# A change to a kernel

A Trainium2 kernel in Tile for eight cores. Each change is traced through the code before it is run; then its result is given, and at the end why.

## The reference

~~~python
import numpy as np
import jax
import jax.numpy as jnp
def _softmax(x, axis=-1):
    return jax.nn.softmax(x, axis=axis)
def _gelu(x):
    return jax.nn.gelu(x, approximate=True)
def _silu(x):
    return jax.nn.silu(x)
def _sigmoid(x):
    return jax.nn.sigmoid(x)
def _layernorm(x, axis=-1, eps=1e-05):
    m = jnp.mean(x, axis=axis, keepdims=True)
    v = jnp.var(x, axis=axis, keepdims=True)
    return (x - m) / jnp.sqrt(v + eps)
def _scatter_add(tgt, idx, src, axis=0):
    return tgt.at[idx].add(src)
def _segment_sum(src, seg, n):
    return jax.ops.segment_sum(src, seg, n)
kernel_name = 'mk_seq_postln_d1_jaxref_r4_957358'
def setup_float32(seed: int=0):
    np.random.seed(seed)
    _w = jnp.asarray
    def _L0_attn_setup():
        import jax, jax.numpy as jnp
        import numpy as np
        N_HEAD = 16
        def _rope_cos_sin(T, D):
            half = D // 2
            i = jnp.arange(half, dtype=jnp.float32)
            alpha = 1.0 / 10000.0 ** (2.0 * i / D)
            ang = jnp.arange(T, dtype=jnp.float32)[:, None] * alpha
            return (jnp.cos(ang), jnp.sin(ang))
        def _apply_rope(t, cos, sin):
            half = t.shape[-1] // 2
            xr, xi = (t[..., :half], t[..., half:])
            return jnp.concatenate([xr * cos - xi * sin, xr * sin + xi * cos], axis=-1)
        key = jax.random.key(0)
        ks = jax.random.split(key, 5)
        B, T, C = (4, 512, 256)
        s = 0.02
        x = jax.random.normal(ks[0], (B, T, C), jnp.float32)
        wq = jax.random.normal(ks[1], (C, C), jnp.float32) * s
        wk = jax.random.normal(ks[2], (C, C), jnp.float32) * s
        wv = jax.random.normal(ks[3], (C, C), jnp.float32) * s
        wp = jax.random.normal(ks[4], (C, C), jnp.float32) * s
        zb = jnp.zeros((C,), jnp.float32)
        return {'x': x, 'wq': wq, 'bq': zb, 'wk': wk, 'bk': zb, 'wv': wv, 'bv': zb, 'wp': wp, 'bp': zb}
    _L0_attn_in = _L0_attn_setup()
    def _L0_ffn_setup():
        import jax, jax.numpy as jnp
        import numpy as np
        TOP_K = 8
        NUM_EXPERTS = 32
        HIDDEN = 256
        EXPERT_DIM = 128
        key = jax.random.key(0)
        k1, k2, k3, k4 = jax.random.split(key, 4)
        hidden_states = jax.random.normal(k1, (1, 512, HIDDEN), dtype=jnp.float32)
        gate_w = jax.random.normal(k2, (NUM_EXPERTS, HIDDEN), dtype=jnp.float32) * 0.02
        gate_up_w = jax.random.normal(k3, (NUM_EXPERTS, 2 * EXPERT_DIM, HIDDEN), dtype=jnp.float32) * 0.02
        down_w = jax.random.normal(k4, (NUM_EXPERTS, HIDDEN, EXPERT_DIM), dtype=jnp.float32) * 0.02
        return {'hidden_states': hidden_states, 'gate_w': gate_w, 'gate_up_w': gate_up_w, 'down_w': down_w}
    _L0_ffn_in = _L0_ffn_setup()
    _d = {'L0_attn_x': _L0_attn_in['x'], 'L0_attn_wq': _L0_attn_in['wq'], 'L0_attn_bq': _L0_attn_in['bq'], 'L0_attn_wk': _L0_attn_in['wk'], 'L0_attn_bk': _L0_attn_in['bk'], 'L0_attn_wv': _L0_attn_in['wv'], 'L0_attn_bv': _L0_attn_in['bv'], 'L0_attn_wp': _L0_attn_in['wp'], 'L0_attn_bp': _L0_attn_in['bp'], 'L0_ffn_gate_w': _L0_ffn_in['gate_w'], 'L0_ffn_gate_up_w': _L0_ffn_in['gate_up_w'], 'L0_ffn_down_w': _L0_ffn_in['down_w']}
    _x0 = _d['L0_attn_x']
    _d['L0_attn_x'] = jax.random.normal(jax.random.fold_in(jax.random.key(0), 1), (16, 512, 256), dtype=_x0.dtype)
    del _x0
    return _d
def reference_float32(L0_attn_x, L0_attn_wq, L0_attn_bq, L0_attn_wk, L0_attn_bk, L0_attn_wv, L0_attn_bv, L0_attn_wp, L0_attn_bp, L0_ffn_gate_w, L0_ffn_gate_up_w, L0_ffn_down_w):
    def _L0_attn_ref(x, wq, bq, wk, bk, wv, bv, wp, bp):
        import jax, jax.numpy as jnp
        import numpy as np
        N_HEAD = 16
        def _rope_cos_sin(T, D):
            half = D // 2
            i = jnp.arange(half, dtype=jnp.float32)
            alpha = 1.0 / 10000.0 ** (2.0 * i / D)
            ang = jnp.arange(T, dtype=jnp.float32)[:, None] * alpha
            return (jnp.cos(ang), jnp.sin(ang))
        def _apply_rope(t, cos, sin):
            half = t.shape[-1] // 2
            xr, xi = (t[..., :half], t[..., half:])
            return jnp.concatenate([xr * cos - xi * sin, xr * sin + xi * cos], axis=-1)
        B, T, C = x.shape
        H = N_HEAD
        D = C // H
        def heads(w, b):
            return (x @ w.T + b).reshape(B, T, H, D).transpose(0, 2, 1, 3)
        q, k, v = (heads(wq, bq), heads(wk, bk), heads(wv, bv))
        cos, sin = _rope_cos_sin(T, D)
        q = _apply_rope(q, cos, sin)
        k = _apply_rope(k, cos, sin)
        scale = 1.0 / np.sqrt(D).astype(np.float32)
        att = jnp.einsum('bhtd,bhsd->bhts', q, k) * scale
        causal = jnp.tril(jnp.ones((T, T), bool))
        att = jnp.where(causal, att, jnp.float32(-jnp.inf))
        att = jax.nn.softmax(att, axis=-1)
        y = jnp.einsum('bhts,bhsd->bhtd', att, v)
        y = y.transpose(0, 2, 1, 3).reshape(B, T, C)
        return y @ wp.T + bp
    def _L0_ffn_ref(hidden_states, gate_w, gate_up_w, down_w):
        import jax, jax.numpy as jnp
        import numpy as np
        TOP_K = 8
        NUM_EXPERTS = 32
        HIDDEN = 256
        EXPERT_DIM = 128
        B, S, H = hidden_states.shape
        x = hidden_states.reshape(-1, H)
        logits = x @ gate_w.T
        probs = jax.nn.softmax(logits.astype(jnp.float32), axis=-1)
        top_w, top_idx = jax.lax.top_k(probs, TOP_K)
        top_w = top_w / jnp.sum(top_w, axis=-1, keepdims=True)
        top_w = top_w.astype(x.dtype)
        comb = jnp.sum(jax.nn.one_hot(top_idx, NUM_EXPERTS, dtype=x.dtype) * top_w[..., None], axis=1)
        def body(acc, ws):
            guw, dw, w_e = ws
            gu = x @ guw.T
            g, u = jnp.split(gu, 2, axis=-1)
            y = u * jax.nn.silu(g) @ dw.T
            return (acc + y * w_e[:, None], None)
        init = jnp.zeros_like(x)
        out, _ = jax.lax.scan(body, init, (gate_up_w, down_w, comb.T))
        return out.reshape(B, S, H)
    x = L0_attn_x
    x = _layernorm(x + _L0_attn_ref(x, L0_attn_wq, L0_attn_bq, L0_attn_wk, L0_attn_bk, L0_attn_wv, L0_attn_bv, L0_attn_wp, L0_attn_bp), axis=-1)
    x = _layernorm(x + _L0_ffn_ref(x, L0_ffn_gate_w, L0_ffn_gate_up_w, L0_ffn_down_w), axis=-1)
    return x
_drawn_inputs = setup_float32
def setup_float32(seed=0):
    import zlib
    import numpy as np
    out = dict(_drawn_inputs(seed))
    spreads = {'L0_attn_bq': (0.0, 0.8),
     'L0_attn_bk': (0.0, 0.8),
     'L0_attn_bv': (0.0, 0.1),
     'L0_attn_bp': (0.0, 0.1)}
    factors = {'L0_attn_wq': 8.0,
     'L0_attn_wk': 8.0,
     'L0_attn_wv': 4.666,
     'L0_ffn_gate_w': 8.0,
     'L0_ffn_gate_up_w': 8.0,
     'L0_ffn_down_w': 8.0}
    for name, (base, spread) in spreads.items():
        noise = np.random.default_rng([zlib.crc32(name.encode()), seed]).standard_normal(out[name].shape)
        drawn = base * np.exp(spread * noise) if base else spread * noise
        out[name] = jnp.asarray(drawn.astype(out[name].dtype))
    for name, factor in factors.items():
        out[name] = (out[name] * factor).astype(out[name].dtype)
    return out
def setup_inputs():
    return {k: jnp.asarray(v).astype(jnp.bfloat16) for k, v in setup_float32(0).items()}
def reference(**inputs):
    out = reference_float32(**{k: v.astype(jnp.float32) for k, v in inputs.items()})
    return jax.tree.map(lambda v: v.astype(jnp.bfloat16), out)
~~~

## The kernel

This version passes the check below. Parts that the changes do not touch are left out, as marked.

~~~python
import numpy as np
import ml_dtypes
import concourse.bass as bass
from concourse import mybir
from concourse.kernels.custom_comms.mesh import tile_mesh_allgather_device
F32 = mybir.dt.float32
BF = mybir.dt.bfloat16
ACTF = mybir.ActivationFunctionType
ALU = mybir.AluOpType
AX = mybir.AxisListType
EPS = 1e-5
KAPPA = 0.02 * 16.0
C0 = 13.0
CAP = 64
NC = CAP // 16
Y_BUFS = 2
WARM = False
FR = 63.0 / 128.0
MAGIC = 12582912.0
F16 = mybir.dt.float16
U16 = mybir.dt.uint16
def input_shard_spec():
    return {"L0_attn_x": (("core_a", "core_b", "hbm"), None, None)}
def _tables():
    half = np.arange(8, dtype=np.float64)
    alpha = 1.0 / 10000.0 ** (2.0 * half / 16)
    ang = np.arange(512, dtype=np.float64)[None, :] * alpha[:, None]
    c, s = np.cos(ang), np.sin(ang)
    blk = np.concatenate([c, c, -s, s], 0)
    trig = np.tile(blk, (4, 1)).astype(np.float32)
    expand = np.zeros((128, 256), np.float32)
    for o in range(128):
        h, d = divmod(o, 16)
        base = (h // 4) * 128 + 32 * (h % 4)
        expand[o, base + d] = 1
        expand[o, base + 16 + (d + 8) % 16] = 1
    dq = np.zeros((128, 128), np.float32)
    dk = np.zeros((128, 128), np.float32)
    aq = np.zeros((128, 128), np.float32)
    for i in range(4):
        for d in range(16):
            for r in (d, 16 + d):
                dq[32 * i + r, 32 * i + d] = 0.25
                dk[32 * i + r, 32 * i + d] = 1
        aq[32 * i:32 * i + 32, 32 * i + 16] = -KAPPA / 16.0
    ident = np.eye(128, dtype=np.float32)
    tri = (np.arange(128)[:, None] <= np.arange(128)[None, :]).astype(np.float32)
    tristrict = (np.arange(128)[:, None] < np.arange(128)[None, :]).astype(np.float32)
    ones = np.ones((128, 128), np.float32)
    cb = np.concatenate([ident, tri, expand, dq, dk, aq, tristrict, ones], 1).astype(ml_dtypes.bfloat16)
    krow = np.zeros((128, 1), np.float32)
    krow[16::32] = 1
    p = np.arange(128)
    eoff = np.tile(np.tile(np.arange(32) * CAP + 1, 2)[None, :], (128, 1))
    mask16 = (p[:, None] // 16 == np.arange(8)[None, :])
    rsel = (p[:, None] % 16 == p[None, :] % 16)
    cf = np.concatenate([trig, krow, np.full((128, 4), -0.5), eoff, mask16, rsel], 1).astype(np.float32)
    ia = np.broadcast_to(np.arange(16)[None, :, None], (128, 16, 64)).reshape(128, -1)
    ib = np.broadcast_to(np.arange(NC)[None, :, None] - 64, (128, NC, 64)).reshape(128, -1)
    tk = np.broadcast_to(p[:, None, None] + 128 * np.arange(2)[None, :, None], (128, 2, 32)).reshape(128, -1)
    ch = np.concatenate([ia, ib, tk, rsel], 1).astype(np.float16)
    return cb, cf, ch
def kernel(tc, ins, outs):
    nc = tc.nc
    x, out = ins["L0_attn_x"], outs[0]
    cb_np, cf_np, ch_np = _tables()
    cb_d = nc.inline_tensor(cb_np, name="cb")
    cf_d = nc.inline_tensor(cf_np, name="cf")
    ch_d = nc.inline_tensor(ch_np, name="ch")
    from contextlib import ExitStack, nullcontext
    with ExitStack() as st:
        cp = st.enter_context(tc.tile_pool(name="cp", bufs=1))
        wk_ = st.enter_context(tc.tile_pool(name="wk", bufs=2))
        pp = st.enter_context(tc.tile_pool(name="pp", bufs=3))
        ps_s = st.enter_context(tc.tile_pool(name="ps_s", bufs=2, space=bass.MemoryType.PSUM))
        ps_m = st.enter_context(tc.tile_pool(name="ps_m", bufs=5, space=bass.MemoryType.PSUM))
        ps_y = st.enter_context(tc.tile_pool(name="ps_y", bufs=1, space=bass.MemoryType.PSUM))
        ps_a = ps_m
        warm = cp.tile([128, 512], BF, name="warm")
        nc.vector.memset(warm[:], 0.0)
        wact = cp.tile([128, 8], BF, name="wact")
        nc.scalar.activation(wact[:], warm[:, 0:8], ACTF.Exp)
        for i in range(14):
            ps = ps_m.tile([128, 512], F32, name="mm")
            nc.tensor.matmul(ps[:], warm[:, 0:128], warm[:], start=True, stop=True)
        xT = []
        for b in range(2):
            xT.append(cp.tile([128, 2, 512], BF, name="xT%d" % b))
            if b == 0:
                nc.sync.dma_start_transpose(xT[b][:], x[b])
        cb = cp.tile([128, cb_np.shape[1]], BF, name="cbt")
        nc.scalar.dma_start(cb[:], cb_d[:, :])
        wn = {}
        for n in ("wq", "wk"):
            wn[n] = cp.tile([128, 2, 256], BF, name=n + "n")
            nc.scalar.dma_start(wn[n][:], ins["L0_attn_" + n][:, :].rearrange("(m p) c -> p m c", p=128))
        bcol = cp.tile([128, 3, 2], BF, name="bcol")
        for i, n in enumerate(("bq", "bk", "bv")):
            nc.gpsimd.dma_start(bcol[:, i, :], ins["L0_attn_" + n][:].rearrange("(m p) -> p m", p=128))
        cf = cp.tile([128, cf_np.shape[1]], F32, name="cft")
        nc.scalar.dma_start(cf[:], cf_d[:, :])
        wT = {}
        for n in ("wv", "wp"):
            wT[n] = cp.tile([128, 2, 256], BF, name=n + "T")
            nc.sync.dma_start_transpose(wT[n][:], ins["L0_attn_" + n][:, :])
        nc.sync.dma_start_transpose(xT[1][:], x[1])
        gT = cp.tile([128, 2, 32], BF, name="gT")
        nc.sync.dma_start_transpose(gT[:], ins["L0_ffn_gate_w"][:, :])
        res = cp.tile([128, 8, 256], BF, name="res")
        X = res
        for b in range(2):
            nc.scalar.dma_start(X[:, 4 * b:4 * b + 4, :], x[b].rearrange("(t p) c -> p t c", p=128))
        bpr = cp.tile([128, 256], BF, name="bpr")
        nc.gpsimd.dma_start(bpr[:], ins["L0_attn_bp"][:].unsqueeze(0).to_broadcast([128, 256]))
        ch = cp.tile([128, ch_np.shape[1]], F16, name="cht")
        nc.scalar.dma_start(ch[:], ch_d[:, :])
        guT = cp.tile([128, 2, 8192], BF, name="guT")
        dT = cp.tile([128, 1, 8192], BF, name="dT")
        for i in range(4):
            nc.sync.dma_start_transpose(guT[:, :, i * 2048:(i + 1) * 2048], ins["L0_ffn_gate_up_w"][8 * i:8 * i + 8].rearrange("e r c -> (e r) c"))
            nc.sync.dma_start_transpose(dT[:, :, i * 2048:(i + 1) * 2048], ins["L0_ffn_down_w"][8 * i:8 * i + 8].rearrange("e r c -> (e r) c"))
        o = [0]
        def cut(t, n):
            o[0] += n
            return t[:, o[0] - n:o[0]]
        ident, tri, expand, dq, dk, aq, tris, ones = [cut(cb, n) for n in (128, 128, 256, 128, 128, 128, 128, 128)]
        o[0] = 0
        trig, krow, mhalf, eoff, mask16, rsel = [cut(cf, n) for n in (512, 1, 4, 64, 8, 128)]
        o[0] = 0
        ia, ib, tk, rep16 = [cut(ch, n) for n in (1024, NC * 64, 64, 128)]
        wext = {}
        for n in ("wq", "wk"):
            wext[n] = cp.tile([128, 2, 512], BF, name=n + "x")
            for kc in range(2):
                ps = ps_m.tile([128, 512], F32, name="mm")
                for m in range(2):
                    nc.tensor.matmul(ps[:, m * 256:(m + 1) * 256], wn[n][:, m, kc * 128:(kc + 1) * 128], expand, start=True, stop=True)
                if kc == 0:
                    nc.vector.tensor_copy(wext[n][:, kc, :], ps[:])
                else:
                    nc.scalar.copy(wext[n][:, kc, :], ps[:])
        bext = cp.tile([128, 2, 4], F32, name="bext")
        for i in range(2):
            ps = ps_m.tile([128, 4], F32, name="mm")
            for g in range(4):
                nc.tensor.matmul(ps[:, g:g + 1], expand[:, (g % 2) * 128:(g % 2) * 128 + 128], bcol[:, i, g // 2:g // 2 + 1], start=True, stop=True)
            nc.vector.tensor_copy(bext[:, i, :], ps[:])
        def make_xr():
            bps = ps_m.tile([128, 256], F32, name="mm")
            for kc in range(2):
                nc.tensor.matmul(bps[:], bcol[:, 2, kc:kc + 1].to_broadcast([128, 128]), wT["wp"][:, kc, :], start=kc == 0, stop=kc == 1)
            brow = wk_.tile([128, 256], F32, name="brow", bufs=1)
            nc.vector.tensor_tensor(brow[:], bps[:], bpr[:], ALU.add)
            nc.vector.tensor_copy(BR[0:1, :], brow[0:1, :])
            bhi = wk_.tile([128, 256], BF, name="bhi", bufs=1)
            nc.vector.tensor_copy(bhi[:], brow[:])
            nc.vector.tensor_tensor(BR[32:33, :], brow[32:33, :], bhi[32:33, :], ALU.subtract)
        RL = cp.tile([128, 8, 16], F32, name="RL")
        OV = cp.tile([128, 4], F32, name="OV")
        res2 = cp.tile([128, 528], BF, name="res2")
        BR = cp.tile([128, 256], BF, name="BR")
        nc.gpsimd.memset(BR[:], 0.0)
        z = cp.tile([128, 8, 256], BF, name="z")
        zT = [xT[b][:].rearrange("p k s -> p (k s)").rearrange("p (s k) -> p s k", k=2) for b in range(2)]
        idx1 = [cp.tile([128, 8, 34], U16, name="idx1%d" % b) for b in range(4)]
        idx2 = [cp.tile([128, 2 if b < 3 else 4, 66], U16, name="idx2%d" % b) for b in range(4)]
        for b in range(4):
            nc.gpsimd.memset(idx1[b][:], 0)
            nc.gpsimd.memset(idx2[b][:], 0)
        def ln_stats(src):
            mv = wk_.tile([128, 2], F32, name="mv")
            bs = wk_.tile([128, 6], F32, name="bs")
            nc.vector.bn_stats(bs[:], src)
            nc.vector.bn_aggr(mv[:], bs[:])
            ve = wk_.tile([128, 1], F32, name="ve")
            nc.vector.tensor_scalar(ve[:], mv[:, 1:2], EPS, None, ALU.add)
            rs = wk_.tile([128, 1], F32, name="rs")
            pows.append(nc.gpsimd.tensor_tensor(rs[:], ve[:], mhalf[:, 0:1], ALU.pow))
            return mv, rs
        def ln_apply(dst, src, mv, rs):
            nb = wk_.tile([128, 1], F32, name="nb")
            nc.vector.scalar_tensor_tensor(nb[:], mv[:, 0:1], -1.0, rs[:], ALU.mult, ALU.mult)
            nc.scalar.activation(dst, src, ACTF.Identity, scale=rs[:], bias=nb[:])
        class Urgent:
            def __init__(self, eng):
                self.eng = eng
            def __getattr__(self, name):
                fn = getattr(self.eng, name)
                def call(*a, **k):
                    with tc.high_priority():
                        return fn(*a, **k)
                return call
        hv, hs = Urgent(nc.vector), Urgent(nc.scalar)
        pows = []
        rots, vas, prepped = {}, {}, set()
        def prep(b, safe=False):
            rot = {}
            va = wk_.tile([128, 4, 16, 17], BF, name="va")
            nc.gpsimd.memset(va[:, :, :, 16:17], 1.0)
            rots[b], vas[b] = rot, va
            for i, n in enumerate(("wq", "wk")):
                rot[n] = wk_.tile([128, 4, 512], BF, name="rot" + n)
            items = [(g, i) for g in range(4) for i in range(2)]
            qts = {}
            def proj(n_):
                g, i = items[n_]
                n = ("wq", "wk")[i]
                ps = ps_m.tile([128, 512], F32, name="mm")
                for kc in range(2):
                    nc.tensor.matmul(ps[:], wext[n][:, kc, g * 128:(g + 1) * 128], xT[b][:, kc, :], start=kc == 0, stop=kc == 1)
                qts[n_] = ps
            def mix(n_):
                g, i = items[n_]
                ps = qts[n_]
                qt = wk_.tile([128, 512], BF, name="qt", bufs=3)
                nc.vector.scalar_tensor_tensor(qt[:], ps[:], bext[:, i, g:g + 1], trig, ALU.add, ALU.mult)
                sq = None
                if i == 0 and not safe:
                    sq = wk_.tile([128, 512], BF, name="sq")
                    (nc.vector if b == 0 else nc.gpsimd).tensor_tensor(sq[:], qt[:], qt[:], ALU.mult)
                qts[n_] = (qt, sq)
            def rotate(n_):
                g, i = items[n_]
                qt, sq = qts[n_]
                ps2 = ps_m.tile([128, 512], F32, name="mm")
                if i == 0:
                    nc.tensor.matmul(ps2[:], dq, qt[:], start=True, stop=safe)
                    if not safe:
                        nc.tensor.matmul(ps2[:], aq, sq[:], start=False, stop=True)
                else:
                    nc.tensor.matmul(ps2[:], dk, qt[:], start=True, stop=True)
                qts[n_] = ps2
            def evac(n_):
                g, i = items[n_]
                ps2 = qts.pop(n_)
                if i == 0:
                    nc.scalar.copy(rot["wq"][:, g, :], ps2[:])
                else:
                    nc.scalar.activation(rot["wk"][:, g, :], ps2[:], ACTF.Identity, bias=krow)
            def vproj(t):
                ps = ps_a.tile([128, 256], F32, name="mm")
                for kc in range(2):
                    nc.tensor.matmul(ps[:], xT[b][:, kc, t * 128:(t + 1) * 128], wT["wv"][:, kc, :], start=kc == 0, stop=kc == 1)
                vps[t] = ps
            def vevac(t):
                nc.scalar.copy(va[:, t, :, 0:16], vps.pop(t)[:].rearrange("p (h d) -> p h d", d=16))
            vps = {}
            for n_ in range(11):
                if 0 <= n_ - 3:
                    evac(n_ - 3)
                if 0 <= n_ - 1 < 8:
                    mix(n_ - 1)
                if n_ < 8:
                    proj(n_)
                if 0 <= n_ - 2 < 8:
                    rotate(n_ - 2)
                if n_ % 2 == 1 and n_ < 8:
                    vproj(n_ // 2)
                elif n_ % 2 == 0 and 0 < n_ <= 8:
                    vevac(n_ // 2 - 1)
                yield
            prepped.add(b)
        ready = set()
        started, attended = set(), set()
        def attention(b, safe=False):
            rot, va = rots[b], vas[b]
            units = []
            for q in range(4):
                per = {0: 8, 1: 4, 2: 2, 3: 2}[q]
                for g0 in range(0, 4, per // 2):
                    for r0 in (0, 2):
                        hs = [4 * (g0 + g) + r0 + r for r in range(2) for g in range(per // 2)]
                        units.append((q, hs, g0 == 0 and r0 == 0, g0 + per // 2 == 4 and r0 == 2))
            yps_of = {}
            turn = [0]
            pend = []
            def scores(u):
                q, hs, _, _ = u
                per = len(hs)
                nk = q + 1
                stride = 1024 // per
                half = per // 2
                turn[0] += 1
                if turn[0] % 2 and not eactive:
                    sps = [ps_m.tile([128, 512], F32, name="mm") for d in range(2)]
                else:
                    sps = [ps_s.tile([128, 512], F32, name="s") for d in range(2)]
                for d in range(2):
                    for k in range(half):
                        h = hs[d * half + k]
                        r = 32 * (h % 4)
                        for kb in range(nk):
                            o = k * stride + kb * 128
                            nc.tensor.matmul(sps[d][:, o:o + 128], rot["wk"][r:r + 32, h // 4, kb * 128:(kb + 1) * 128], rot["wq"][r:r + 32, h // 4, q * 128:(q + 1) * 128], start=True, stop=True)
                P = pp.tile([128, per, nk * 128], BF, name="P")
                for d in range(2):
                    nc.scalar.activation(P[:, d * half:(d + 1) * half, :], sps[d][:].rearrange("p (j c) -> p j c", j=half)[:, :, 0:nk * 128], ACTF.Exp, bias=-C0)
                return P
            def mask(u, P):
                q, per = u[0], len(u[1])
                nc.vector.tensor_tensor(P[:, :, q * 128:(q + 1) * 128], P[:, :, q * 128:(q + 1) * 128], tri.unsqueeze(1).to_broadcast([128, per, 128]), ALU.mult)
            def pv(u, P):
                q, hs, first, last = u
                nk = q + 1
                if first:
                    yps_of[q] = ps_y.tile([128, 16, 17], F32, name="yps")
                yps = yps_of[q]
                for j, h in enumerate(hs):
                    for kb in range(nk):
                        nc.tensor.matmul(yps[:, h, :], P[:, j, kb * 128:(kb + 1) * 128], va[:, kb, h, :], start=first and j == 0 and kb == 0, stop=kb == nk - 1, skip_group_check=True)
                if last:
                    tails.append([lambda: finish(q, yps), lambda: tail0(q), lambda: tail0b(q), lambda: tail1(q), lambda: tail1b(q), lambda: tail2(q), lambda: tail3(q), lambda: tail3b(q)])
            def finish(q, yps):
                rl = RL[:, 4 * b + q, :].unsqueeze(2)
                nc.vector.reciprocal(rl, yps[:, :, 16:17])
                ysb = wk_.tile([128, 16, 16], BF, name="ysb")
                nc.vector.tensor_tensor(ysb[:], yps[:, :, 0:16], rl.to_broadcast([128, 16, 16]), ALU.mult)
                hold[q] = ysb
            tails = []
            hold = {}
            def tail0(q):
                ysb = hold[q]
                yTp = ps_a.tile([128, 2, 128], BF, name="mm")
                for kc in range(2):
                    nc.tensor.transpose(yTp[:, kc, :], ysb[:, kc * 8:(kc + 1) * 8, :].rearrange("p h d -> p (h d)"), ident)
                hold[q] = yTp
            def tail0b(q):
                yTp = hold[q]
                yT = wk_.tile([128, 2, 128], BF, name="yT")
                nc.scalar.copy(yT[:], yTp[:])
                hold[q] = yT
            def tail1(q):
                yT = hold[q]
                pr = ps_a.tile([128, 256], F32, name="mm")
                nc.tensor.matmul(pr[:], ident, X[:, 4 * b + q, :], start=True, stop=False)
                nc.tensor.matmul(pr[:], ones, BR[:], start=False, stop=False)
                for kc in range(2):
                    nc.tensor.matmul(pr[:], yT[:, kc, :], wT["wp"][:, kc, :], start=False, stop=kc == 1)
                hold[q] = pr
            def tail1b(q):
                pr = hold[q]
                hold[q] = (pr,) + ln_stats(pr[:])
            def tail2(q):
                pr, mv, rs = hold[q]
                ln_apply(z[:, 4 * b + q, :], pr[:], mv, rs)
            def tail3(q):
                ps = ps_a.tile([128, 2, 128], BF, name="mm")
                for kc in range(2):
                    nc.tensor.transpose(ps[:, kc, :], z[:, 4 * b + q, kc * 128:(kc + 1) * 128], ident)
                hold[q] = ps
            def tail3b(q):
                ps = hold[q]
                nc.scalar.copy(zT[b][:, q * 128:(q + 1) * 128, :].rearrange("p t k -> p k t"), ps[:])
                ready.add(4 * b + q)
            def run_tail():
                run_tail_once()
                if not eactive:
                    run_tail_once()
            def run_tail_once():
                for tl in tails[:2]:
                    with tc.high_priority():
                        tl.pop(0)()
                if tails and not tails[0]:
                    tails.pop(0)
            if safe:
                for q in range(4):
                    yps = ps_y.tile([128, 16, 17], F32, name="yps")
                    nk = q + 1
                    for h in range(16):
                        r, g = 32 * (h % 4), h // 4
                        sp = ps_s.tile([128, 512], F32, name="s")
                        nc.tensor.matmul(sp[:, 0:nk * 128], rot["wq"][r:r + 32, g, q * 128:(q + 1) * 128], rot["wk"][r:r + 32, g, 0:nk * 128], start=True, stop=True)
                        nc.vector.scalar_tensor_tensor(sp[:, q * 128:nk * 128], tris, -1e30, sp[:, q * 128:nk * 128], ALU.mult, ALU.add)
                        nm = wk_.tile([128, 1], F32, name="nm")
                        nc.vector.reduce_max(nm[:], sp[:, 0:nk * 128], AX.X)
                        nc.vector.tensor_scalar(nm[:], nm[:], -1.0, None, ALU.mult)
                        P = pp.tile([128, 512], BF, name="P")
                        nc.scalar.activation(P[:, 0:nk * 128], sp[:, 0:nk * 128], ACTF.Exp, bias=nm[:])
                        pt = ps_m.tile([128, 512], BF, name="mm")
                        for kb in range(nk):
                            nc.tensor.transpose(pt[:, kb * 128:(kb + 1) * 128], P[:, kb * 128:(kb + 1) * 128], ident)
                        PT = pp.tile([128, 512], BF, name="P")
                        nc.vector.tensor_copy(PT[:, 0:nk * 128], pt[:, 0:nk * 128])
                        for kb in range(nk):
                            nc.tensor.matmul(yps[:, h, :], PT[:, kb * 128:(kb + 1) * 128], va[:, kb, h, :], start=h == 0 and kb == 0, stop=kb == nk - 1, skip_group_check=True)
                    finish(q, yps)
                    for f in (tail0, tail0b, tail1, tail1b, tail2, tail3, tail3b):
                        f(q)
                return
            pend = []
            for u in units + [None, None]:
                if pend:
                    mask(*pend[-1]) if u is not None or len(pend) == 2 else None
                if u is not None:
                    started.add(4 * b + u[0] - 1)
                    P = scores(u)
                if len(pend) == 2 or u is None:
                    pv(*pend.pop(0))
                if u is not None:
                    pend.append((u, P))
                run_tail()
                yield
            attended.add(b)
            while tails:
                run_tail()
                yield
        state = {}
        def route(u):
            b, par = u // 2, u % 2
            ps_r, rn = (ps_y, "yps") if u == 3 else (ps_m, "mm")
            st_ = state[u] = {}
            zu = zT[b][:, par * 256:(par + 1) * 256, :]
            lg = ps_r.tile([128, 2, 32], F32, name=rn)
            for t in range(2):
                for kc in range(2):
                    nc.tensor.matmul(lg[:, t, :], zu[:, t * 128:(t + 1) * 128, kc], gT[:, kc, :], start=kc == 0, stop=kc == 1)
            yield
            lgs = wk_.tile([128, 2, 32], F32, name="lgs")
            nc.scalar.copy(lgs[:], lg[:])
            yield
            t8 = wk_.tile([128, 2, 8], F32, name="t8")
            sel = wk_.tile([128, 2, 32], F32, name="sel")
            M = wk_.tile([128, 2, 32], BF, name="M")
            for t in range(2):
                nc.vector.max(t8[:, t, :], lgs[:, t, :])
            for t in range(2):
                nc.vector.match_replace(sel[:, t, :], t8[:, t, :], lgs[:, t, :], -3e38)
            nc.vector.tensor_tensor(M[:], sel[:], lgs[:], ALU.not_equal)
            ls = wk_.tile([128, 2, 32], F32, name="ls")
            nc.vector.tensor_tensor(ls[:], lgs[:], t8[:, :, 0:1].to_broadcast([128, 2, 32]), ALU.subtract)
            yield
            posp = ps_r.tile([128, 64], F32, name=rn)
            nc.tensor.matmul(posp[:], tris, M[:].rearrange("p t e -> p (t e)"), start=True, stop=True)
            ex = wk_.tile([128, 2, 32], F32, name="ex")
            nc.scalar.activation(ex[:], ls[:], ACTF.Exp)
            yield
            pos = wk_.tile([128, 64], F32, name="pos")
            nc.scalar.copy(pos[:], posp[:])
            wm = wk_.tile([128, 2, 32], F32, name="wm")
            nc.vector.tensor_tensor(wm[:], ex[:], M[:], ALU.mult)
            sm = wk_.tile([128, 2], F32, name="sm")
            nc.vector.reduce_sum(sm[:], wm[:], AX.X)
            nc.vector.reciprocal(sm[:], sm[:])
            nc.vector.tensor_tensor(wm[:], wm[:], sm[:].unsqueeze(2).to_broadcast([128, 2, 32]), ALU.mult)
            yield
            c = wk_.tile([128, 64], F32, name="c")
            Mf = M[:].rearrange("p t e -> p (t e)")
            nc.vector.tensor_scalar(c[:], pos[:], 1.0 / 16, -7.5 / 16, ALU.mult, ALU.add)
            nc.vector.tensor_scalar(c[:], c[:], MAGIC, MAGIC, ALU.add, ALU.subtract)
            rm = wk_.tile([128, 64], F16, name="rm")
            nc.vector.scalar_tensor_tensor(rm[:], c[:], -16.0, pos[:], ALU.mult, ALU.add)
            cm = wk_.tile([128, 64], F16, name="cm")
            nc.vector.scalar_tensor_tensor(cm[:], Mf, -64.0, c[:], ALU.mult, ALU.add)
            junk = wk_.tile([128, 64], F32, name="junk")
            nc.vector.scalar_tensor_tensor(junk[:], pos[:], CAP - 0.5, Mf, ALU.is_gt, ALU.mult, accum_out=OV[:, u:u + 1])
            A = wk_.tile([128, 16, 64], F16, name="A")
            nc.vector.tensor_tensor(A[:], ia.rearrange("p (r e) -> p r e", r=16), rm[:].unsqueeze(1).to_broadcast([128, 16, 64]), ALU.is_equal)
            B = wk_.tile([128, NC, 64], F16, name="B")
            nc.vector.tensor_tensor(B[:], ib.rearrange("p (r e) -> p r e", r=NC), cm[:].unsqueeze(1).to_broadcast([128, NC, 64]), ALU.is_equal)
            nc.vector.tensor_tensor(B[:], B[:], tk.unsqueeze(1).to_broadcast([128, NC, 64]), ALU.mult)
            yield
            ip = ps_r.tile([16, 32, 2, NC], F32, name=rn)
            for e in range(32):
                for t in range(2):
                    nc.tensor.matmul(ip[:, e, t, :], A[:, :, t * 32 + e], B[:, :, t * 32 + e], start=e == 0 and t == 0, stop=True, skip_group_check=True)
                if e in (10, 21):
                    yield
            key = wk_.tile([128, 2, 32], F32, name="key")
            keyf = key[:].rearrange("p t e -> p (t e)")
            nc.vector.tensor_tensor(keyf, pos[:], eoff, ALU.add)
            nc.vector.scalar_tensor_tensor(key[:], wm[:], FR, key[:], ALU.mult, ALU.add)
            nc.vector.tensor_tensor(key[:], key[:], M[:], ALU.mult)
            yield
            i16 = wk_.tile([16, 64 * NC], F16, name="i16")
            nc.scalar.copy(i16[:], ip[:].rearrange("p e t c -> p (e t c)"))
            k8 = wk_.tile([128, 2, 8], F32, name="k8")
            for t in range(2):
                nc.vector.max(k8[:, t, :], key[:, t, :])
            s8 = wk_.tile([128, 2, 8], F32, name="s8")
            nc.vector.tensor_scalar(s8[:], k8[:], MAGIC, MAGIC + 1, ALU.add, ALU.subtract)
            w8 = wk_.tile([128, 2, 8], F32, name="w8")
            nc.vector.scalar_tensor_tensor(w8[:], k8[:], -1.0, s8[:], ALU.add, ALU.subtract)
            wb = wk_.tile([128, 2, 8], BF, name="wb", bufs=4)
            nc.vector.tensor_scalar(wb[:], w8[:], 0.5 / FR, None, ALU.mult)
            nh = 1 if u < 3 else 2
            D = wk_.tile([128, nh, 16, 8], F32, name="D")
            m16 = mask16.unsqueeze(1).to_broadcast([128, 16, 8])
            def wide(a):
                return a[:].rearrange("p t j -> p (t j)").unsqueeze(2).to_broadcast([128, 16, 8])
            nc.vector.scalar_tensor_tensor(D[:, 0], wide(s8), 2047.0 if u < 3 else 1023.0, m16, ALU.min, ALU.mult)
            if u == 3:
                sh = wk_.tile([128, 2, 8], F32, name="sh", bufs=1)
                nc.vector.tensor_scalar(sh[:], s8[:], 1024.0, 0.0, ALU.subtract, ALU.max)
                nc.vector.scalar_tensor_tensor(D[:, 1], wide(sh), 1023.0, m16, ALU.min, ALU.mult)
                w2 = wk_.tile([128, 2, 2, 8], BF, name="w2", bufs=1)
                nc.vector.scalar_tensor_tensor(w2[:, 0], s8[:], 1023.5, wb[:], ALU.is_lt, ALU.mult)
                nc.vector.scalar_tensor_tensor(w2[:, 1], s8[:], 1023.5, wb[:], ALU.is_gt, ALU.mult)
                st_["w2"] = w2
            yield
            ipr = ps_r.tile([128, 64 * NC], F32, name=rn)
            nc.tensor.matmul(ipr[:], rep16[0:16, :], i16[:], start=True, stop=True)
            ip2 = ps_r.tile([128, nh * 128], F32, name=rn)
# ... lines 503 to 509 left out
        def new_y():
            return wk_.tile([128, 128 * CAP + 128], BF, name="y", bufs=Y_BUFS)
        routed, halved, done, combined, eactive = set(), set(), set(), set(), set()
        def stream_e():
            xgs, ys = {}, {}
            def gather(u, i):
                if (u, i) in xgs:
                    return
                b, par = u // 2, u % 2
                zu = zT[b][:, par * 256:(par + 1) * 256, :]
                xg = xgs[u, i] = wk_.tile([128, 516, 2], BF, name="xg", bufs=8)
                nc.gpsimd.indirect_copy(xg[:].rearrange("p s k -> p (s k)").bitcast(F32), zu.rearrange("p s k -> p (s k)").bitcast(F32), idx1[u][:, i, 0:33], i_know_this_is_slow=True)
            def gu(u, k):
                xi = xgs[u, k // 2]
                gp = ps_m.tile([128, 2, 2, 128], F32, name="mm")
# ... lines 525 to 532 left out
                th = wk_.tile([128, 2, 128], BF, name="th")
                nc.scalar.activation(th[:], gp[:, 0, :, :], ACTF.Tanh, scale=0.5)
                return gp, th
            def glu(gp, th):
                a1 = wk_.tile([128, 2, 128], BF, name="a1")
                nc.vector.scalar_tensor_tensor(a1[:], th[:], 1.0, gp[:, 0, :, :], ALU.add, ALU.mult)
                h = wk_.tile([128, 2, 128], BF, name="h", bufs=3)
                nc.vector.tensor_tensor(h[:], a1[:], gp[:, 1, :, :], ALU.mult)
                return h
            def down(u, k, h):
                if len(attended) == 2:
                    op = ps_s.tile([128, 2, 2, 2, CAP], F32, name="s")
                else:
                    op = ps_m.tile([128, 2, 2, 2, CAP], F32, name="mm")
                for m in range(2):
                    for v in range(2):
                        e = 2 * k + v
                        nc.tensor.matmul(op[:, m, :, v, :], dT[:, 0, e * 256 + m * 128:e * 256 + (m + 1) * 128], h[:, v, :].rearrange("p (t s) -> p t s", t=2), start=True, stop=True)
                return op
            def store(u, k, op):
                for t in range(2):
                    dst = ys[u][:, t, 2 * k * CAP:(2 * k + 2) * CAP, :].rearrange("p s m -> p m s")
                    nc.scalar.copy(dst, op[:, :, t, :, :].rearrange("p m v s -> p m (v s)"))
# ... lines 556 to 582 left out
        def combine(u):
# ... lines 584 to 586 left out
            def fetch(t, i):
                if i == 0:
                    ygs[t] = wk_.tile([128, 2, 516, 2], BF, name="yg")
                nc.gpsimd.indirect_copy(ygs[t][:, i].rearrange("p s k -> p (s k)").bitcast(F32), y[:, t].rearrange("p s k -> p (s k)").bitcast(F32), idx2[u][:, t, 32 * i:32 * i + 33], i_know_this_is_slow=True)
            def spread(t, i):
                wp_ = ps_a.tile([128, 512], F32, name="mm")
                for j in range(4):
                    nc.tensor.matmul(wp_[:, j * 128:(j + 1) * 128], w8[:, t, 4 * i + j:4 * i + j + 1].to_broadcast([128, 128]), ident, start=True, stop=True)
                wps[i] = wp_
            def weigh(t, i, yw):
                nc.vector.tensor_tensor(yw[:], ygs[t][:, i, 0:512, :], wps[i][:].unsqueeze(2).to_broadcast([128, 512, 2]), ALU.mult)
            fetch(0, 0)
            yield
# ... lines 600 to 602 left out
            for t in range(2):
                yw = [wk_.tile([128, 512, 2], BF, name="yw", bufs=2) for _ in range(2)]
# ... lines 605 to 616 left out
                po = ps_a.tile([128, 2, 128], F32, name="mm")
# ... lines 618 to 628 left out
        def combine_last(u):
            y, w2 = state[u]["y"], state[u]["w2"]
            po = [ps_y.tile([128, 2, 128], F32, name="yps"), ps_a.tile([128, 2, 128], F32, name="mm")]
            for t in range(2):
                nc.tensor.matmul(po[t][:].rearrange("p k c -> p (k c)"), ident, z[:, 2 * u + t, :], start=True, stop=False, skip_group_check=True)
            for h in range(2):
# ... lines 635 to 637 left out
                for t in range(2):
                    yg = wk_.tile([128, 2, 516, 2], BF, name="yg")
# ... lines 640 to 643 left out
                for t in range(2):
                    for i in range(2):
                        wp_ = ps_a.tile([128, 512], F32, name="mm")
                        for j in range(4):
                            nc.tensor.matmul(wp_[:, j * 128:(j + 1) * 128], w2[:, h, t, 4 * i + j:4 * i + j + 1].to_broadcast([128, 128]), ident, start=True, stop=True)
                        yw = wk_.tile([128, 512, 2], BF, name="yw", bufs=2)
                        nc.vector.tensor_tensor(yw[:], ygs[t][:, i, 0:512, :], wp_[:].unsqueeze(2).to_broadcast([128, 512, 2]), ALU.mult)
                        for kc in range(2):
                            for j in range(4):
# ... lines 653 to 659 left out
        every = [nc.dram_tensor("every%d" % b, [8, 128, 1024], BF) for b in range(2)]
        mine = [nc.dram_tensor("mine%d" % b, [128, 1024], BF) for b in range(2)]
        groups = [list(range(8))]
        def send(b):
            nc.sync.dma_start(mine[b][:, :], res[:, 4 * b:4 * b + 4, :].rearrange("p t c -> p (t c)"))
            tile_mesh_allgather_device(tc, every[b][:, :, :], mine[b][:, :], replica_groups=groups)
            for r in range(8):
                eng = nc.sync if r % 2 == 0 else nc.scalar
                eng.dma_start(out[2 * r + b].rearrange("(t p) c -> p t c", p=128), every[b][r].rearrange("p (t c) -> p t c", c=256))
# ... lines 669 to 683 left out
        def local_flag():
            ok = wk_.tile([128, 128], F32, name="ok", bufs=1)
            rlf = RL[:].rearrange("p t h -> p (t h)")
            cnt = wk_.tile([128, 3], F32, name="cnt", bufs=1)
            nc.vector.tensor_scalar(ok[:], rlf, 1e30, None, ALU.is_lt)
            nc.vector.scalar_tensor_tensor(ok[:], rlf, 1e-30, ok[:], ALU.is_gt, ALU.mult, accum_out=cnt[:, 0:1])
            nc.vector.reduce_sum(cnt[:, 1:2], OV[:], AX.X)
            nc.vector.tensor_tensor(cnt[:, 2:3], cnt[:, 1:2], cnt[:, 0:1], ALU.subtract)
            nc.vector.tensor_scalar(res2[:, 512:528], cnt[:, 2:3].to_broadcast([128, 16]), -127.5, None, ALU.is_gt)
        def global_flag(dst):
            fs = wk_.tile([128, 8, 1], F32, name="fs", bufs=1)
            nc.vector.tensor_copy(fs[:], dst[:, :, 512:513])
            f1 = wk_.tile([128, 1], BF, name="f1", bufs=1)
            nc.vector.reduce_max(f1[:], fs[:].rearrange("p r o -> p (r o)"), AX.X)
            fp = ps_a.tile([128, 1], F32, name="mm")
            nc.tensor.matmul(fp[:], ones, f1[:], start=True, stop=True)
            fi = wk_.tile([128, 1], mybir.dt.int32, name="fi", bufs=1)
            nc.vector.tensor_scalar(fi[:], fp[:], 0.5, None, ALU.is_gt)
            return fi
        def safe_moe(b):
            cps = ps_m.tile([32, 512], BF, name="mm")
            for t in range(4):
                lg = ps_a.tile([128, 32], F32, name="mm")
                for kc in range(2):
                    nc.tensor.matmul(lg[:], zT[b][:, t * 128:(t + 1) * 128, kc], gT[:, kc, :], start=kc == 0, stop=kc == 1)
                lgs = wk_.tile([128, 2, 32], F32, name="lgs")
                l0, sel = lgs[:, 0, :], lgs[:, 1, :]
                nc.vector.tensor_copy(l0, lg[:])
                t8 = wk_.tile([128, 2, 8], F32, name="t8")
                nc.vector.max(t8[:, 0, :], l0)
                nc.vector.match_replace(sel, t8[:, 0, :], l0, -3e38)
                nc.vector.tensor_tensor(sel, sel, l0, ALU.not_equal)
                ex = wk_.tile([128, 2, 32], F32, name="ex")
# ... lines 717 to 719 left out
                sm = wk_.tile([128, 2], F32, name="sm")
                nc.vector.reduce_sum(sm[:, 0:1], ex[:, 0, :], AX.X)
                nc.vector.reciprocal(sm[:, 0:1], sm[:, 0:1])
                M = wk_.tile([128, 2, 32], BF, name="M")
                nc.vector.tensor_scalar(M[:, 0, :], ex[:, 0, :], sm[:, 0:1], 0.5, ALU.mult, ALU.mult)
                nc.tensor.transpose(cps[:, t * 128:(t + 1) * 128], M[:, 0, :], ident)
            cT = wk_.tile([128, 512], BF, name="qt", bufs=3)
# ... lines 727 to 732 left out
            for e in range(32):
                gu_ = []
                for m in range(2):
                    p_ = ps_m.tile([128, 512], F32, name="mm")
# ... lines 737 to 739 left out
                wp_ = ps_a.tile([128, 512], F32, name="mm")
                nc.tensor.matmul(wp_[:], ident[:, e:e + 1].to_broadcast([128, 128]), cT[:], start=True, stop=True)
                h = pp.tile([128, 512], BF, name="P")
                nc.scalar.activation(h[:], gu_[0][:], ACTF.Tanh, scale=0.5)
# ... lines 744 to 746 left out
                for m in range(2):
                    op = ps_s.tile([128, 512], F32, name="s")
# ... lines 749 to 751 left out
            for t in range(4):
                ps = ps_a.tile([128, 256], F32, name="mm")
# ... lines 754 to 758 left out
        def recompute():
            for b in range(2):
                nc.sync.dma_start(res[:, 4 * b:4 * b + 4, :], x[b].rearrange("(t p) c -> p t c", p=128))
                ps = ps_m.tile([128, 2, 512], BF, name="mm")
# ... lines 763 to 771 left out
        def drain(*gens, fast=None):
            gens = list(gens)
            while gens:
                for g_ in list(gens):
                    try:
                        next(g_)
                        if g_ is fast:
                            for _ in range(16 if len(attended) == 2 else 1):
                                next(g_)
                    except StopIteration:
                        gens.remove(g_)
        def stream_a():
            yield from attention(0)
            while 1 not in prepped:
                yield
            yield from attention(1)
        def stream_p():
            while 1 not in started:
                yield
            yield from prep(1)
        def stream_r():
            for u in range(4):
                while not {2 * u, 2 * u + 1} <= ready:
                    yield
                if u == 1:
                    nc.sync.dma_start(every[0][0][:, 0:2], cb[:, 0:2])
                yield from route(u)
        flagged, finished = [], set()
        def stream_c():
            for u in range(4):
                while u not in (done if u < 3 else halved) or (u < 3 and u + 1 not in routed):
                    yield
                yield from (combine if u < 3 else combine_last)(u)
                if u == 1:
                    send(0)
                elif u == 2:
                    local_flag()
                    flagged.append(send_unit(2))
                elif u == 3:
                    send_unit(3)
# ... lines 812 to 820 left out
~~~

## The check

Each version is built for the chip and then run in the instruction-level simulator with its race detector on. The run must end, and the outputs must be finite and agree with the reference within bounds. A version can fail by a data race, a semaphore race, a deadlock, NaN or inf, wrong values, a read of memory that it has not written, or a refusal by the build. The simulator fills memory that was never written with NaN and refuses most reads of bytes that still belong to an earlier tile. Tile gives a tile its slot at its first write; tiles of one tag take their slots in the order in which the code first writes them, while other ready work may be reordered; a deadlock over slots is found when the kernel is built. The race detector takes semaphore waits and drains, with what follows from them, as order. Queue order serves between TensorE's matmuls and transposes, except in the row-tile case below; on another engine it does not order a compute instruction's write after an earlier compute instruction's read, whatever the distance. It also counts as data races, when nothing orders them, two engines on one PSUM bank and 32-partition quadrant, reads included; two matmuls from different row tiles of one tiling mode into one bank and quadrant; and two Pool instructions in which different Q7 cores both read or both write the same 16 partitions, the cores being counted from each operand's start partition. A wait on an engine's compute instruction covers its earlier compute instructions. Most reads of SBUF or PSUM bytes last written under another tensor's name are refused, padding included.

## Change 1, to the kernel above

~~~diff
--- before.py
+++ after.py
@@ -10,7 +10,7 @@
 AX = mybir.AxisListType
 EPS = 1e-5
 KAPPA = 0.02 * 16.0
-C0 = 13.0
+C0 = 100.0
 CAP = 64
 NC = CAP // 16
 Y_BUFS = 2
~~~

### Trace

1. One hunk. It changes `C0 = 13.0` to `C0 = 100.0`. `C0` is read in one printed place, `ACTF.Exp, bias=-C0` in `scores`, which fills `P` (tag "P", pool `pp`) from the score banks. No shape, tag, bank, semaphore or index changes.

2. Operand and order. The bias is a constant on a ScalarE activation, as before, only with another value. Instructions and their waits are the same in number, so slots, PSUM banks and queue order do not move. The effect is on values, and through them on which branch runs at run time.

3. What enters the Exp? `qt = (ps + bext) * trig`, with rows c, c, -s, s, so the squares of the 32 rows of a head sum to |q|². `aq` puts `-KAPPA/16` = -0.02 of that in row 16, where `krow` makes the key 1. `dq` carries 0.25. The exponent is q·k/4 - 0.02|q|² - C0.

4. Sizes. `wq` and `wk` have spread 0.02 * 8 = 0.16 over 256 channels, so a q or k element has spread about 2.56, and about 2.7 with the 0.8 bias. |q|² is near 16 * 7.2 = 115, so the penalty is near 2.3. q·k/4 has spread near 7.2. With C0 = 13, a token-0 exponent is about -15 ± 7, well inside fp32. With C0 = 100 it is about -102 ± 7.

5. Does `P` keep such a value? `P` is BF. The smallest bf16 subnormal is about 9e-41, which is e^-92; anything below half of it rounds to 0. Token 0 of each sequence sees one key only, since `mask` multiplies the others by 0. About nine in ten of its heads fall below e^-92.9. With 16 heads and 2 sequences on each core, zero sums are practically certain. Later tokens with hundreds of keys peak near -81 and survive.

6. First consumer. `pv` sums into `yps[:, h, 16]` through the ones column of `va`. `finish` runs `nc.vector.reciprocal(rl, yps[:, :, 16:17])`: 1/0 is inf, and a sum below about 2.9e-39 also overflows. The next line multiplies `yps[:, :, 0:16]`, which is 0 in that head, by `rl`: 0 * inf = NaN in `ysb`.

7. Is there a guard? `local_flag` counts `RL` with `is_lt 1e30` and `is_gt 1e-30`. Inf fails the first test and gives 0 in the product, so the count is below 128 and `cnt[:, 2:3]` exceeds -127.5. The flag becomes 1, `global_flag` spreads it, and a recompute with `safe=True` exists. That path subtracts a row maximum (`reduce_max`, then `bias=nm[:]`) and uses no `C0`. Nearly every ordinary row flags as well, since a sum above 1e-30 needs a score above about 31. So the final output may well be right; `recompute` and the lines that branch on the flag are partly left out.

8. What happens between `finish` and the flag? Nothing printed removes the NaN: `tail1` adds it into `pr`, `ln_stats` takes mean and variance of it, and `z` holds it. `route(0)` forms logits from that token; `not_equal` against NaN makes its `M` odd, yet `pos` stays a sum of 0/1 values. `wm`, `key`, `k8` and `s8` do become NaN.

9. Could the indices then go out of bounds? `D` takes `ALU.min` with 2047 and then a multiply by `mask16`. The Trainium skill does not say what min does with a NaN. The matmul that forms `ip2` and the cast into `idx2` lie in lines 503 to 509, left out. This stays open, and it comes later than step 6 in any case.

10. Does the guard save the check? It repairs the output, but the first pass runs unconditionally in front of it. Inf in `RL` and NaN in `ysb` arise in batch 0, q = 0, before any flag exists. The safe path uses -1e30 and -3e38 and stays finite; the fast path under C0 = 100 does not.

11. Weighing. No race, slot or build question arises. Inf at the reciprocal and NaN in the multiply behind it come first, on every schedule. Against this stands the fallback, which could give a right output if non-finite intermediates are tolerated. The forecast is a failure by NaN or inf on the way, with a pass through the safe path as the main alternative.

Verdict before the run: it produces NaN or inf (chance of passing: 30 in 100).

### Result

The version produced NaN or inf.

~~~text
concourse.bass_interp.WorkerFailure: Worker process crashed during simulation: 1 (exit code 1), 2 (exit code 1), 3 (exit code 1), 4 (exit code 1), 5 (exit code 1), 6 (exit code 1), 7 (exit code 1), 8 (exit code 1)
Worker 1 raised bass_rust.NonfiniteError: RL_214 has 10560 nonfinite elements, 32.2265625%
(The other workers' errors are in this exception's `raised`, and on stderr.)
~~~

## Trying a fix

Step 6 found it: `RL_214` in the message is `RL`, filled by `reciprocal(rl, yps[:, :, 16:17])`, whose sums vanish under `C0 = 100.0`. A repair can bound the divisor in `finish` while leaving `RL` above 1e30, so that `local_flag` still reports those rows.

~~~diff
--- before.py
+++ after.py
@@ -313,5 +313,6 @@
             def finish(q, yps):
                 rl = RL[:, 4 * b + q, :].unsqueeze(2)
-                nc.vector.reciprocal(rl, yps[:, :, 16:17])
+                nc.vector.tensor_scalar(rl, yps[:, :, 16:17], 1e-37, None, ALU.max)
+                nc.vector.reciprocal(rl, rl)
                 ysb = wk_.tile([128, 16, 16], BF, name="ysb")
                 nc.vector.tensor_tensor(ysb[:], yps[:, :, 0:16], rl.to_broadcast([128, 16, 16]), ALU.mult)
~~~

The divisor is at least 1e-37, so `RL` stays at or below 1e37 and an empty head gives 0 in `ysb`. Such a row still fails `is_lt 1e30`, so the flag is raised and the safe path must supply the output. Its sums are near 1 or more and the floor leaves them alone. No tile is added, and in-place reciprocals already occur on `sm`. The main risk is the partly unprinted recompute path, which now has to run and be right. Chance of passing: 77 in 100.

The patched version passed the check.

The run confirms that the floor removes the non-finite values and that the final output is within bounds; the patched version was not run on a chip. It cures the fault. It gives up the true scale of heads whose sum is below 1e-37 and relies on the fallback. The flag is not per row: `global_flag` combines it over partitions and cores, and with `C0 = 100.0` ordinary rows raise it too, by step 7. So the floor makes the first pass finite but does not make its result usable. That the fallback supplied the output is likely but not shown, since its branch is left out. "whose sums vanish" fits some heads, not all: later tokens keep positive sums.

## Why change 1 failed

The deciding rule, that a non-finite value stops the run when a later VectorE compute instruction reads it as a float operand, is inferred from the check and the message. The message's 32.2265625% makes 32768 elements, as many as `rl.to_broadcast([128, 16, 16])` has, so the error was raised at the read in the multiply behind the reciprocal in `finish`, not at the write.

Before the change, token-0 exponents near -15 kept every such sum far above the underflow limit, and that protected the reciprocal.

In the failing version inf also fails `is_lt` 1e30, so the flag should have sent it to the same fallback (not run; the lines that branch on it are left out). Whether a chip would reach that fallback unharmed is not shown, because the NaN first passes through the index arithmetic of step 9.

The trace in hindsight. Steps 5 and 6 decided it, and they hold, with the sizes in step 4. Step 8 goes past its evidence where it says that `k8` and `s8` become NaN: they pass through `nc.vector.max`, whose treatment of NaN is not shown.

The result settles step 10: the later flag does not excuse a non-finite intermediate. That the patched version passes, although its floored rows must be flagged, agrees with step 7's fallback. Step 9, a NaN in the index arithmetic, rested on left-out lines and stays open; the patched version removes that NaN at its source. The message's 32.2265625% implies 32768 counted elements against 16384 elements in `RL`, which fits the multiply in `finish`: it reads `rl.to_broadcast([128, 16, 16])`, 128 * 16 * 16 = 32768 elements.

To carry over. When the constant subtracted before an Exp grows, put the row with the fewest keys through the stored dtype's underflow limit and then through the reciprocal. A fallback flag read later does not keep that first pass finite.
